# Post-layernorm transformer block with causal attention and top-2 mixture of experts

A Trainium2 kernel in raw Bass, and a series of changes to it. Each change is traced through the code, then its result is given.

The kernel walks `SEQS` sequences in four steps each, numbered `d = n * QUADS + q`, and each step handles two pairs of heads. PE writes scores and transposed probabilities to `ps_s`, Q and K projections to `ps_a`, and V projections and attention outputs to `ps_b` and `ps_f`. ACT and DVE take maxima and exponentials and copy PSUM into SBUF buffers such as `pt`, `v` and `ot`, while Pool splits outputs into high and low parts, normalises rows and scatters tokens to expert queues by indirect DMA. A second loop of `NJ` steps runs the expert layers on those queues. Every engine has its own program, and counting semaphores such as `pt_first_ready`, `o_ready` and `ot_done` order them.

## The inputs

The reference program's inputs, by name, type and shape:

~~~text
L0_attn_x: float32 [32, 256, 128]
L0_attn_Wq: float32 [16, 128, 64]
L0_attn_Wk: float32 [16, 128, 64]
L0_attn_Wv: float32 [16, 128, 64]
L0_attn_bq: float32 [16, 64]
L0_attn_bk: float32 [16, 64]
L0_attn_bv: float32 [16, 64]
L0_attn_Wo: float32 [1024, 128]
L0_attn_bo: float32 [128]
L0_ffn_gamma: float32 [128]
L0_ffn_beta: float32 [128]
L0_ffn_router_w: float32 [8, 128]
L0_ffn_W1: float32 [8, 128, 512]
L0_ffn_W2: float32 [8, 512, 128]
~~~

## The kernel

This version passes the check below. Parts that the changes do not touch are left out, as marked.

~~~python
from contextlib import ExitStack
import concourse.bass as bass
from concourse import mybir
F32 = mybir.dt.float32
F32R = mybir.dt.float32r
BF16 = mybir.dt.bfloat16
U32 = mybir.dt.uint32
I32 = mybir.dt.int32
ALU = mybir.AluOpType
ACT = mybir.ActivationFunctionType
AX = mybir.AxisListType
P = 128
EPS = 1e-5
ROUTER_TEMP = 1.5
MASKED = -1e30
PAIRS = 8
TOP = 2
BLOCKS = 2
ROWS = BLOCKS * P
WBUFS = 4
YBUFS = 4
FIN = 4
NO_TOKEN = 1e6
def postln_block(nc, x, wq, wk, wv, bq, bk, bv, wo, bo, gamma, beta, router_wt, w1, w2, out):
    SEQS, S, D = x.shape
    TILES = S // P
    HD = wq.shape[1]
    HEADS = 2 * PAIRS
    DH = HD // HEADS
    E = router_wt.shape[1]
    HID = w1.shape[1] // E
    CH = HID // P
    assert (S, D, DH, E, CH, TILES) == (256, P, 64, PAIRS, 4, 2)
    QUADS = PAIRS // 2
    LAST = SEQS * QUADS
    SCALE = DH ** -0.5
    TOKENS = SEQS * S
    CAP = TOKENS + ROWS
    TAIL = ROWS + 3 * S
    LINE = D + 5
    TOK, SLOT, GATE, MORE, KEEP = D, D + 1, D + 2, D + 3, D + 4
    NJ = (TOP * TOKENS + E * (ROWS - 1)) // ROWS
    COUNTED = SEQS - 4
    NJ1 = -(-(TOP * COUNTED * S - E * (ROWS - 1)) // ROWS)
    STEPS_PER_EXPERT = -(-TOKENS // ROWS)
    FINS = TOKENS // P // FIN
    queue = nc.dram_tensor("queue", (E * CAP + ROWS, LINE), F32, kind="Internal").ap()
    w1_split = nc.dram_tensor("w1_split", (P, E, 2 * HID), F32, kind="Internal").ap()
    y_tok = nc.dram_tensor("y_tok", (TOP * TOKENS, D), F32, kind="Internal").ap()
    with ExitStack() as ctx:
        def sb(name, shape, dt=F32):
            return ctx.enter_context(nc.sbuf_tensor(name, shape, dt))
        def psum(name, shape):
            return ctx.enter_context(nc.psum_tensor(name, shape, F32))
        def sem(name):
            return ctx.enter_context(nc.semaphore(name))
# ... lines 57 to 288 left out
        def expert_out(j, i):
            return (ps_b if j % 2 == 0 else ps_a[:, 1])[:, i * P:(i + 1) * P]
# ... lines 291 to 294 left out
        def ranks_at(n):
            return ps_s[:, 1, 0, 384:384 + (TILES + 1) * E] if n < SEQS else ps_f[:, 384:384 + (TILES + 1) * E]
        def outputs_at(s):
            return ps_b if s % 2 == 0 or s == LAST - 1 else ps_f
        def second_v_at(count):
            return ps_b if count == SEQS * 4 else ps_f
        def projection_at():
            return ps_f[:, S:S + TILES * D].rearrange("p (i d) -> p i d", i=TILES)
        def f_sum(f):
            return ps_s[:, f // 2 % 2, f % 2, :]
        def sequences(step):
            for n in range(SEQS):
                for q in range(QUADS):
                    step(n, q, n * QUADS + q)
        MID = range(1, SEQS)
        LATE = range(2, SEQS)
# ... lines 311 to 390 left out
        def _(pool):
# ... lines 392 to 429 left out
            LINKS = 8
            def norm(n):
                link = lambda k: (n - 1) * LINKS + k
                par = (n - 1) % 2
                mean, var = mv[:, :, 0], mv[:, :, 1]
                pool.wait_ge(mv_done, n)
                pool.tensor_scalar(ln_b[:], var, 1.0 + EPS, EPS * EPS, ALU.mult, ALU.add).then_inc(ln_link, 1)
                pool.tensor_tensor(ln_negmean[:], mean, neg_one[:, 0:TILES], ALU.mult).then_inc(ln_link, 1)
                pool.tensor_tensor(ln_a[:], var, eps_sb[:, 0:TILES], ALU.add).then_inc(ln_link, 1)
                pool.wait_ge(ln_link, link(3))
                pool.tensor_tensor(ln_r12[:], ln_b[:], neg_half[:, 0:TILES], ALU.pow).then_inc(ln_link, 1)
                if n >= 3:
                    pool.wait_ge(tokens_sent[par], (n - 1 - par) * (TILES * TOP * 8))
                pool.tensor_tensor(z[:, par, :, TOK], z[:, par, :, TOK], two_seqs[:], ALU.add)
                pool.wait_ge(ln_link, link(4))
                pool.tensor_tensor(ln_shift_z[:], ln_negmean[:], ln_r12[:], ALU.mult).then_inc(ln_link, 1)
                pool.wait_ge(ln_link, link(5))
                for i in range(TILES):
                    ins = pool.tensor_scalar(z[:, par, i, 0:D], res[:, i, :], ln_r12[:, i:i + 1],
                                             ln_shift_z[:, i:i + 1], ALU.mult, ALU.add)
                ins.then_inc(z_done, 1)
                pool.tensor_tensor(ln_r1[:], ln_a[:], neg_half[:, 0:TILES], ALU.pow).then_inc(ln_link, 1)
                pool.tensor_tensor(ln_br[:], ln_b[:], ln_r12[:], ALU.mult).then_inc(ln_link, 1)
                pool.wait_ge(ln_link, link(6))
                pool.tensor_tensor(ln_r1neg[:], ln_r1[:], neg_two[:], ALU.mult).then_inc(ln_link, 1)
                pool.wait_ge(ln_link, link(8))
                pool.tensor_tensor(z[:, par, :, KEEP], ln_br[:], ln_r1neg[:], ALU.mult).then_inc(keep_done, 1)
            def slots(n):
                pool.wait_ge(ranks_done, n - 1)
                for i in range(TILES):
                    ins = pool.tensor_tensor(slot_part[:, i], chosen[:, i],
                                             slot_if[:, i].unsqueeze(1).to_broadcast([P, TOP, E]), ALU.mult)
                ins.then_inc(slot_part_done, 1)
                pool.wait_ge(slot_part_done, n - 1)
                half = slot_part[:].rearrange("p i k (a e) -> p (i k) a e", a=2)
                pool.tensor_tensor(slot_four[:], half[:, :, 0], half[:, :, 1], ALU.add).then_inc(slot_link, 1)
                pool.wait_ge(slot_link, (n - 2) * 2 + 1)
                half = slot_four[:].rearrange("p k (a e) -> p k a e", a=2)
                pool.tensor_tensor(slot_two[:], half[:, :, 0], half[:, :, 1], ALU.add).then_inc(slot_link, 1)
                pool.wait_ge(slot_link, (n - 2) * 2 + 2)
                pool.tensor_tensor(slot_f[:].rearrange("p i k -> p (i k)"), slot_two[:, :, 0], slot_two[:, :, 1], ALU.add
                                   ).then_inc(slot_f_done, 1)
                pool.wait_ge(slot_f_done, n - 1)
                if n >= 4:
                    pool.wait_ge(tokens_sent[n % 2], (n - 2 - n % 2) * (TILES * TOP * 8))
                pool.tensor_copy(slot_now[:, n % 2, :], slot_f[:].rearrange("p i k -> p (i k)"))
                pool.wait_ge(z_done, n - 1)
                pool.tensor_copy(z[:, n % 2, :, SLOT], slot_f[:, :, 1])
                pool.wait_ge(gates_done, n - 1)
                pool.tensor_copy(z[:, n % 2, :, GATE], gates[:, :, 0])
                pool.tensor_tensor(z[:, n % 2, :, MORE], gates[:, :, 1], gates[:, :, 0], ALU.subtract
                                   ).then_inc(slots_done, 1)
            def send_tokens(n, i):
                par = n % 2
                if i == 0:
                    pool.wait_ge(slots_done, n - 1)
                    pool.wait_ge(keep_done, n - 1)
                    if n == SEQS - 1:
                        pool.wait_ge(tails_zeroed, 16 * E)
                for k in range(TOP):
                    col = i * TOP + k
                    pool.indirect_dma_start(
                        queue, bass.IndirectOffsetOnAxis(ap=slot_now[:, par, col:col + 1], axis=0),
                        z[:, par, i, :], None).then_inc(tokens_sent[par], 16)
            def rest_of_w1(e):
                pool.wait_ge(w1_hi_done, e + 1)
                if e >= 2:
                    pool.wait_ge(w1_stored[e % 2], e // 2 * 16)
                pool.tensor_tensor(w1_part[:, e % 2, 1].bitcast(F32R), w1_raw[:, e], w1_part[:, e % 2, 0], ALU.subtract
                                  ).then_inc(w1_lo_done, 1)
            def residual_input(n):
                pool.wait_ge(bo_done, 1)
                if n >= 2:
                    pool.wait_ge(res_done, n - 1)
                pool.wait_ge(x_loaded[(n - 1) % 2], ((n - 1) // 2 + 1) * 16)
                for i in range(TILES):
                    ins = pool.tensor_tensor(xb[:, i, :], x_raw[:, (n - 1) % 2, i, :], bo_sb[:], ALU.add)
                ins.then_inc(xb_done, 1)
            def round_outputs(s):
                m, first = s // QUADS, s % QUADS * 2
                pool.wait_ge(ot_done, s + 1)
                if m >= 1:
                    pool.wait_ge(out_half_ready, 2 * m - (1 if first < 4 else 0))
                pool.tensor_copy(ot_hi[:, first:first + 2, :], ot[:, s % 2]).then_inc(ot_hi_done, 1)
            def rest_of_outputs(s):
                first = s % QUADS * 2
                pool.wait_ge(ot_hi_done, s + 1)
                pool.tensor_tensor(ot_lo[:, first:first + 2, :], ot[:, s % 2], ot_hi[:, first:first + 2, :].bitcast(F32),
                                   ALU.subtract).then_inc(ot_lo_done, 1)
            def split_projection():
                pool.wait_ge(wo_loaded, 16)
                pool.tensor_copy(wo_hi[:], wo_sb[:]).then_inc(wo_hi_done, 1)
                pool.wait_ge(wo_hi_done, 1)
                pool.tensor_tensor(wo_lo[:], wo_sb[:], wo_hi[:].bitcast(F32), ALU.subtract).then_inc(wo_lo_done, 1)
            def step(n, q, d):
                if q in (0, 2) and n in MID:
                    round_outputs(d - 4)
                    pool.wait_ge(scores_ready, d * 2 + 1)
                    rest_of_outputs(d - 4)
                    round_outputs(d - 3)
                    rest_of_outputs(d - 3)
                if q == 0 and n - 1 in LATE:
                    slots(n - 1)
                    send_tokens(n - 1, 0)
                if q == 1 and n in MID:
                    pool.wait_ge(scores_ready, d * 2 + 1)
                    residual_input(n)
                if q == 1 and n - 1 in LATE:
                    send_tokens(n - 1, 1)
                if q == 3 and 2 <= n <= E + 1:
                    pool.wait_ge(scores_ready, d * 2 + 1)
                    rest_of_w1(n - 2)
                if q == 3 and n in MID:
                    norm(n)
            pool.wait_ge(small_loaded, 16 * 5)
            split_projection()
            sequences(step)
            for s in range(LAST - 4, LAST - 2):
                round_outputs(s)
                rest_of_outputs(s)
            slots(SEQS - 1)
            send_tokens(SEQS - 1, 0)
            for s in range(LAST - 2, LAST):
                round_outputs(s)
                rest_of_outputs(s)
            residual_input(SEQS)
            send_tokens(SEQS - 1, 1)
            norm(SEQS)
            slots(SEQS)
            for i in range(TILES):
                send_tokens(SEQS, i)
            for j in range(NJ):
                if j == 9:
                    slots(SEQS + 1)
                    for i in range(TILES):
                        send_tokens(SEQS + 1, i)
                pool.wait_ge(m_dest_done, j + 1)
                pool.wait_ge(m_rows_done, j + 1)
                for i in range(BLOCKS):
                    pool.indirect_dma_start(
                        y_tok, bass.IndirectOffsetOnAxis(ap=m_dest[:, j % (2 * YBUFS), i:i + 1], axis=0),
                        m_y[:, j % YBUFS, i, :], None, bounds_check=TOP * TOKENS - 1, oob_is_err=False
                    ).then_inc(m_y_sent[j % YBUFS], 16)
            for f in range(FINS):
                par = f % 2
# ... lines 575 to 581 left out
        def _(act):
# ... lines 583 to 586 left out
            def evacuate_qk(d, pair):
                c = d % QUADS * 2 + pair
                act.wait_ge(qk_ready, d * 2 + pair + 1)
                act.activation(qk[:, pair, 0, :], ps_a[:, pair, 0:S], ACT.Identity, bias=bq_sb[:, c:c + 1])
                act.activation(qk[:, pair, 1, :], ps_a[:, pair, S:2 * S], ACT.Identity, bias=bk_sb[:, c:c + 1]
                               ).then_inc(qk_done, 1)
            def evacuate_second_v(count, half):
                act.wait_ge(v_ready, count)
                act.activation(v[:, 1, half * 512:(half + 1) * 512], second_v_at(count)[:], ACT.Copy).then_inc(v_second_done, 1)
            def exponentials(d, pair, h):
                row = probs[:, d % 2, pair, h, :]
                act.wait_ge(wide_max_done, d * 4 + pair * 2 + h + 1)
                act.activation(row[:, 0:2 * P], row[:, 0:2 * P], ACT.Exp, scale=-1.0,
                               bias=neg_max[:, pair, h, 0:1], accum_out=sums[:, d % 2, pair, h, 0:1])
                act.wait_ge(max_done, d * 4 + pair * 2 + h + 1)
                act.activation(row[:, 2 * P:3 * P], row[:, 2 * P:3 * P], ACT.Exp, scale=-1.0,
                               bias=neg_max[:, pair, h, 1:2], accum_out=sums[:, d % 2, pair, h, 1:2]
                               ).then_inc(exp_done, 1)
            act.wait_ge(xt_ready, 1)
            act.activation(xt_hi[:, 0, :], ps_f[:, 0:S], ACT.Copy).then_inc(xt_hi_done, 1)
            def round_weights(half, i):
                cols = slice(half * 512, (half + 1) * 512)
                act.wait_ge(attn_w_loaded[half * 3 + i], 16)
                act.activation(wqkv_hi[:, i, cols], wqkv_raw[:, i, cols], ACT.Copy, scale=SCALE if i == 0 else 1.0
                               ).then_inc(attn_w_hi, 1)
            for i in range(3):
# ... lines 613 to 620 left out
            def router_exponentials(n):
                act.wait_ge(r_diff_done, n - 1)
                act.activation(r_exp[:], r_diff[:], ACT.Exp, scale=1.0 / ROUTER_TEMP).then_inc(r_exp_done, 1)
            def copy_outputs(s):
                act.wait_ge(o_ready, s + 1)
                if s >= 2:
                    act.wait_ge(ot_lo_done, s - 1)
                act.activation(ot[:, s % 2].rearrange("p c t -> p (c t)"), outputs_at(s)[:], ACT.Copy
                               ).then_inc(ot_done, 1)
            def copy_projection(n):
                act.wait_ge(out_half_ready, 2 * n)
                if n >= 2:
                    act.wait_ge(proj_ready, n - 1)
                act.activation(out_t[:], ps_f[:, 0:S], ACT.Copy).then_inc(out_t_done, 1)
            def round_input(n):
                act.wait_ge(xt_ready, n + 2)
                act.activation(xt_hi[:, (n + 1) % 2, :], ps_b[:, 0:S], ACT.Copy).then_inc(xt_hi_done, 1)
            def first_pt(d):
                act.wait_ge(pt_first_ready, d)
                act.activation(pt[:, (d - 1) % 2, 0], ps_s[:, 0, :, 0:3 * P], ACT.Copy).then_inc(pt_first_done, 1)
            def step(n, q, d):
                if q == 1 and n in LATE:
                    router_exponentials(n)
                if d < LAST:
                    for h in range(2):
                        exponentials(d, 0, h)
                if q == 2 and n + 1 < SEQS:
                    round_input(n)
                if q == 0 and n in MID:
                    evacuate_second_v(n * 4, 1)
                if d == LAST - 1:
                    copy_outputs(d - 3)
                if d < LAST:
                    for h in range(2):
                        exponentials(d, 1, h)
                if d >= 3 and q in (1, 3) and d < LAST - 1:
                    copy_outputs(d - 3)
                if d == LAST - 1:
                    copy_outputs(d - 2)
                if d == LAST - 1:
                    first_pt(d)
                    act.wait_ge(zt_ready, n)
                    act.activation(xnt[:], ps_f[:, 0:S], ACT.Identity, scale=gamma_sb[:, 0:1],
                                   bias=beta_sb[:, 0:1]).then_inc(xnt_done, 1)
                if q == 3 and 1 <= n < SEQS - 1:
                    act.wait_ge(zt_ready, n)
                    act.activation(xnt[:].rearrange("p (i t) -> p i t", i=TILES), ps_s[:, 1, :, 3 * P:4 * P],
                                   ACT.Identity, scale=gamma_sb[:, 0:1], bias=beta_sb[:, 0:1]).then_inc(xnt_done, 1)
                if d + 1 < LAST:
                    evacuate_qk(d + 1, 0)
                if 1 <= d < LAST - 1 and q < 3:
                    first_pt(d)
                if q == 2 and n in MID:
                    copy_projection(n)
                if d + 1 < LAST:
                    evacuate_qk(d + 1, 1)
                if q == 3 and d < LAST - 1:
                    act.wait_ge(pt_second_ready, d)
                    act.activation(pt[:, (d - 1) % 2, 1], ps_s[:, 1, :, 0:3 * P], ACT.Copy).then_inc(pt_second_done, 1)
                if 3 <= d < LAST - 1 and q in (1, 3):
                    copy_outputs(d - 2)
                if q == 2 and n == SEQS - 1:
                    evacuate_second_v(n * 4 + 4, 1)
                if q == 3 and 1 <= n <= E:
                    e = n - 1
                    act.wait_ge(w1_loaded, 16)
                    if e >= 2:
                        act.wait_ge(w1_stored[e % 2], e // 2 * 16)
                    act.activation(w1_part[:, e % 2, 0].bitcast(F32R), w1_raw[:, e], ACT.Copy).then_inc(w1_hi_done, 1)
                if q == 0 and n < SEQS:
                    evacuate_second_v(n * 4 + 2, 0)
            sequences(step)
            def affine(j):
                act.wait_ge(m_xt_ready, j + 1)
                if j >= 2:
                    act.wait_ge(m_xlo_done, j - 1)
                    act.wait_ge(m_z_ready, (j - 1) * 2)
                act.activation(m_xf[:, j % 2, :], ps_a[:, 0, 0:ROWS], ACT.Identity, scale=gamma_sb[:, 0:1],
                               bias=beta_sb[:, 0:1]).then_inc(m_xnt_done, 1)
                act.wait_ge(m_xnt_done, j + 1)
                act.activation(m_xhi[:, j % 2, :], m_xf[:, j % 2, :], ACT.Copy).then_inc(m_xhi_done, 1)
            def keep(j):
                act.wait_ge(m_scale_done, j + 1)
                if j >= 3:
                    act.wait_ge(m_rows_done, j - 2)
                for i in range(BLOCKS):
                    ins = act.activation(m_keep[:, j % 3, i, :], m_x[:, j % WBUFS, i, 0:D], ACT.Copy,
                                         scale=m_scale[:, j % 2, i:i + 1])
                ins.then_inc(m_keep_done, 1)
            affine(0)
            copy_outputs(LAST - 2)
            first_pt(LAST)
            copy_outputs(LAST - 1)
            router_exponentials(SEQS)
            for j in range(NJ):
                if 1 <= j < NJ - 1:
                    affine(j + 1)
                for half in range(2):
                    act.wait_ge(m_z_ready, j * 2 + half + 1)
                    if j >= 1:
                        act.wait_ge(m_h_done, (j - 1) * 2 + half + 1)
                    act.activation(m_tanh[:, 2 * half:2 * half + 2, :], ps_s[:, half, :, 0:ROWS], ACT.Tanh, scale=0.5
                                   ).then_inc(m_tanh_done, 1)
                if j == 0:
# ... lines 725 to 728 left out
                if j == 3:
                    act.wait_ge(zt_ready, SEQS)
                    act.activation(xnt[:], ps_f[:, 0:S], ACT.Identity, scale=gamma_sb[:, 0:1],
                                   bias=beta_sb[:, 0:1]).then_inc(xnt_done, 1)
                if j == 5:
                    router_exponentials(SEQS + 1)
# ... lines 735 to 742 left out
        def _(dve):
            def rest_of_weights(half, i):
                cols = slice(half * 512, (half + 1) * 512)
                dve.wait_ge(attn_w_hi, half * 3 + i + 1)
                if i == 0:
                    ins = dve.scalar_tensor_tensor(out=wqkv_lo[:, 0, cols], in0=wqkv_raw[:, 0, cols], scalar=SCALE,
                                                   in1=wqkv_hi[:, 0, cols].bitcast(F32), op0=ALU.mult, op1=ALU.subtract)
                else:
                    ins = dve.tensor_tensor(wqkv_lo[:, i, cols], wqkv_raw[:, i, cols], wqkv_hi[:, i, cols].bitcast(F32),
                                            ALU.subtract)
                ins.then_inc(attn_w_lo, 1)
            def rest_of_xt(count, par):
                dve.wait_ge(xt_hi_done, count)
                dve.tensor_tensor(xt_lo[:, par, :], (ps_f if count == 1 else ps_b)[:, 0:S], xt_hi[:, par, :].bitcast(F32), ALU.subtract
                                  ).then_inc(xt_lo_done, 1)
            dve.wait_ge(bq_loaded, 16)
# ... lines 759 to 785 left out
            def first_table(part):
                if part == 0:
                    link(dve.tensor_tensor(t_used[:], t_count[:].unsqueeze(2).to_broadcast([P, E, STEPS_PER_EXPERT]),
                                           step_rows[:].unsqueeze(1).to_broadcast([P, E, STEPS_PER_EXPERT]), ALU.is_ge))
                if part == 1:
                    link(dve.tensor_reduce(t_steps[:], t_used[:], AX.X, ALU.add))
                if part == 2:
                    cumulate(t_steps[:])
                    link(dve.tensor_scalar(t_jump[:], t_steps[:], -float(ROWS), float(CAP), ALU.mult, ALU.add))
                if part == 3:
                    past_experts(0, NJ1)
                if part == 4:
                    count_experts(0, NJ1)
                if part == 5:
                    find_offsets(0, NJ1)
                    link(dve.scalar_tensor_tensor(out=t_row[:, 0:NJ1], in0=step_no[:, 0:NJ1], scalar=float(ROWS),
                                                  in1=t_offset[:, 0:NJ1], op0=ALU.mult, op1=ALU.add))
                if part == 6:
                    dve.tensor_scalar(tab_w[:, 0:NJ1], t_expert[0:1, 0:NJ1], float(E - 1), float(HID), ALU.min, ALU.mult)
                    dve.tensor_scalar(tab_e[:, 0:NJ1], t_expert[0:1, 0:NJ1], float(E - 1), None, ALU.min)
                    dve.tensor_scalar(tab_x[:, 0:NJ1], t_row[0:1, 0:NJ1], float(E * CAP), None, ALU.min
                                      ).then_inc(first_table_done, 1)
# ... lines 808 to 902 left out
            def statistics(n):
                dve.wait_ge(res_done, n)
                for i in range(TILES):
                    ins = dve.bn_stats(stats[:, i, :], res[:, i, :])
                ins.then_inc(stats_done, 1)
# ... lines 908 to 922 left out
            def router_difference(n):
# ... lines 924 to 927 left out
                dve.tensor_tensor(r_diff[:], logits, r_negmax[:].unsqueeze(2).to_broadcast([P, TILES, E]),
                                  ALU.add).then_inc(r_diff_done, 1)
            def places(n):
                dve.wait_ge(ranks_ready, n - 1)
# ... lines 932 to 938 left out
            def second_pt(d):
                dve.wait_ge(pt_second_ready, d)
                dve.tensor_copy(pt[:, (d - 1) % 2, 1], ps_s[:, 1, :, 0:3 * P]).then_inc(pt_second_done, 1)
            def residual(n):
                dve.wait_ge(proj_ready, n)
                dve.wait_ge(xb_done, n)
                if n >= 2:
                    dve.wait_ge(z_done, n - 1)
                dve.tensor_tensor(res[:], projection_at(), xb[:], ALU.add).then_inc(res_done, 1)
            def step(n, q, d):
# ... lines 949 to 954 left out
                if d < LAST:
# ... lines 956 to 960 left out
                    if q == 0 and n in MID:
                        evacuate_first_v(n * 4 - 1, 1)
                    if q == 0 and n in LATE:
                        router_difference(n)
                    if q == 2 and n in LATE:
                        places(n)
                    if q == 1 and n in LATE:
                        reciprocals(d, 0)
                        find_top(n)
# ... lines 970 to 977 left out
                        scale(d, 1, 1)
                    else:
                        normalise(d, 0)
                if q == 2 and n + 1 < SEQS:
                    rest_of_xt(n + 2, (n + 1) % 2)
                if q == 2 and n == SEQS - 1:
                    evacuate_first_v(n * 4 + 3, 1)
                if n in (SEQS - 3, SEQS - 2):
                    keep_counts(n, q)
                if n == 0 and q == 1:
                    dve.wait_ge(bo_ready, 1)
                    dve.tensor_tensor(bo_sb[:], ps_f[:, 0:D], bo_sb[:], ALU.add).then_inc(bo_done, 1)
                if d == 0:
                    rest_of_weights(1, 0)
                    rest_of_weights(1, 1)
                if d == 1:
                    rest_of_weights(1, 2)
                if d == LAST - 1 or (q in (0, 2) and n >= 1):
                    second_pt(d)
                if d < LAST and not (q == 1 and n in LATE):
                    normalise(d, 1)
                if q == 2 and n in MID:
                    residual(n)
                    statistics(n)
                if q == 3 and d < LAST - 1:
                    dve.wait_ge(pt_first_ready, d)
                    dve.tensor_copy(pt[:, (d - 1) % 2, 0], ps_s[:, 0, :, 0:3 * P]).then_inc(pt_first_done, 1)
                elif 1 <= d < LAST - 1 and (q == 1 or n == 0):
                    second_pt(d)
                if SEQS - 2 <= n and d < LAST - 1:
                    first_table(d - (SEQS - 2) * QUADS)
                if q == 0 and n in MID:
                    evacuate_first_v(n * 4 + 1, 0)
            sequences(step)
            def destinations(j):
                dve.wait_ge(m_x_loaded[j % WBUFS], (j // WBUFS + 1) * 16)
                line = m_x[:, j % WBUFS]
                dve.scalar_tensor_tensor(out=m_second[:, j % 2, :], in0=line[:, :, SLOT], scalar=t_row[:, j:j + 1],
                                         in1=row_no[:], op0=ALU.subtract, op1=ALU.is_equal
                                         ).then_inc(m_second_done, 1)
                dve.wait_ge(m_second_done, j + 1)
                if j >= 2 * YBUFS:
                    dve.wait_ge(m_y_sent[j % YBUFS], (j // YBUFS - 1) * BLOCKS * 16)
                dve.scalar_tensor_tensor(out=m_dest[:, j % (2 * YBUFS), :], in0=m_second[:, j % 2, :], scalar=float(TOKENS),
                                         in1=line[:, :, TOK], op0=ALU.mult, op1=ALU.add).then_inc(m_dest_done, 1)
                if j >= 2:
# ... lines 1024 to 1052 left out
            for j in range(NJ):
# ... lines 1054 to 1058 left out
                for half in range(2):
# ... lines 1060 to 1062 left out
                    dve.scalar_tensor_tensor(out=m_h[:, j % 2, 2 * half:2 * half + 2, :],
                                             in0=m_tanh[:, 2 * half:2 * half + 2, :], scalar=1.0,
                                             in1=ps_s[:, half, :, 0:ROWS], op0=ALU.add, op1=ALU.mult
                                             ).then_inc(m_h_done, 1)
                if j == 0:
# ... lines 1068 to 1105 left out
        def _(pe):
# ... lines 1107 to 1119 left out
            def v_projection(par, half, tile, dst):
                toks, cols = slice(tile * P, (tile + 1) * P), slice(half * 512, (half + 1) * 512)
                product(dst[:], split_terms(xt_hi[:, par, toks], xt_lo[:, par, toks], wqkv_hi[:, 2, cols],
                                             wqkv_lo[:, 2, cols])).then_inc(v_ready, 1)
            def scores(pair):
                for h in range(2):
                    r = slice(h * DH, (h + 1) * DH)
                    pe.matmul(ps_s[:, pair, h, 0:2 * P], qk[r, pair, 0, P:2 * P], qk[r, pair, 1, :], start=True, stop=True)
                for h in range(2):
                    r = slice(h * DH, (h + 1) * DH)
                    ins = pe.matmul(ps_s[:, pair, h, 2 * P:3 * P], qk[r, pair, 0, 0:P], qk[r, pair, 1, 0:P], start=False,
                                    stop=True, skip_group_check=True)
                ins.then_inc(scores_ready, 1)
            def attention_output(s, pair):
                c, dst_bank = s % QUADS * 2 + pair, outputs_at(s)
                for k, dst, src in ((0, slice(0, 2 * P), slice(0, 2 * P)), (1, slice(P, 2 * P), slice(2 * P, 3 * P))):
                    for h in range(2):
                        r = slice(h * DH, (h + 1) * DH)
                        cols = slice(pair * S + dst.start, pair * S + dst.stop)
                        ins = pe.matmul(dst_bank[r, cols], v[:, k, c * P + h * DH:c * P + (h + 1) * DH],
                                        pt[:, s % 2, pair, h, src],
                                        start=(k == 0), stop=(k == 1), skip_group_check=True)
                return ins
            def transpose_probs(buf, pair):
                for h in range(2):
                    for dst, src in ((0, 2 * P), (P, 0), (2 * P, P)):
                        ins = pe.transpose(ps_s[:, pair, h, dst:dst + P], probs[:, buf, pair, h, src:src + P], ident[:])
                return ins
            def first_transposes(d):
                pe.wait_ge(probs_done, d * 2 - 1)
                pe.wait_ge(max_done, min(d * 4 + 2, LAST * 4))
                transpose_probs((d - 1) % 2, 0).then_inc(pt_first_ready, 1)
            def router_logits(n):
                for i in range(TILES):
                    ins = pe.matmul(logits_at(n)[:, i * E:(i + 1) * E], xnt[:, i * P:(i + 1) * P],
                                    rw_sb[:], start=True, stop=True)
                ins.then_inc(logits_ready, 1)
# ... lines 1157 to 1184 left out
            def transpose_input(n):
                for i in range(TILES):
                    ins = pe.transpose((ps_f if n == 0 else ps_b)[:, i * P:(i + 1) * P], x_raw[:, n % 2, i, :], ident[:])
                ins.then_inc(xt_ready, 1)
            def transpose_x(j):
# ... lines 1190 to 1192 left out
                for i in range(BLOCKS):
                    ins = pe.transpose(ps_a[:, 0, i * P:(i + 1) * P], m_x[:, j % WBUFS, i, 0:D], ident[:])
                ins.then_inc(m_xt_ready, 1)
            def first_half_of_v(n):
                if n == 0:
                    pe.wait_ge(attn_w_lo, 3)
                    pe.wait_ge(xt_lo_done, 1)
                else:
                    pe.wait_ge(v_first_done, n * 2)
                v_projection(n % 2, 0, 0, ps_b)
            def rest_of_first_half_of_v(n):
                if n >= 1:
                    pe.wait_ge(v_second_done, n * 2)
                v_projection(n % 2, 0, 1, ps_f)
            def second_half_of_v(n):
                pe.wait_ge(ot_done, n * QUADS + 1)
                if n == 0:
                    pe.wait_ge(attn_w_lo, 6)
                v_projection(n % 2, 1, 0, ps_b)
                pe.wait_ge(ot_done, n * QUADS + 2)
                v_projection(n % 2, 1, 1, ps_f)
            def outputs(s):
                pe.wait_ge(pt_first_done, s + 1)
                pe.wait_ge(pt_second_done, s + 1)
                for pair in range(2):
                    ins = attention_output(s, pair)
                ins.then_inc(o_ready, 1)
            def next_input(n):
                if n == 0:
                    pe.wait_ge(v_first_done, 1)
                else:
                    pe.wait_ge(ot_done, n * QUADS - 1)
                pe.wait_ge(x_loaded[(n + 1) % 2], ((n + 1) // 2 + 1) * 16)
                transpose_input(n + 1)
            def step(n, q, d):
                first_pair = lambda: qk_projection((d + 1) // QUADS % 2, (d + 1) % QUADS * 2, 0)
                second_pair = lambda: qk_projection((d + 1) // QUADS % 2, (d + 1) % QUADS * 2 + 1, 1)
                def second_transposes():
                    pe.wait_ge(max_done, min(d * 4 + 4, LAST * 4))
                    pe.wait_ge(probs_done, d * 2)
                    transpose_probs((d - 1) % 2, 1).then_inc(pt_second_ready, 1)
                for pair in range(2):
                    pe.wait_ge(qk_done, d * 2 + pair + 1)
                    if d >= 2:
                        pe.wait_ge((pt_first_done, pt_second_done)[pair], d - 1)
                    scores(pair)
                if q == 0:
                    if n >= 1:
                        second_half_of_v(n - 1)
                    else:
                        first_half_of_v(0)
                    first_pair()
                    if n in LATE:
                        pe.wait_ge(xnt_done, n - 1)
                        pe.wait_ge(max_done, d * 4 + 4)
                        router_logits(n)
                    if n >= 1:
                        first_transposes(d)
                        if n in LATE:
                            pe.wait_ge(r_diff_done, n - 1)
                        second_transposes()
                    second_pair()
                    if n >= 1:
                        first_half_of_v(n)
                    rest_of_first_half_of_v(n)
                if q == 1:
                    if n >= 1:
                        pe.wait_ge(v_first_done, n * 2 + 1)
                        pe.wait_ge(v_second_done, n * 2)
                        outputs(d - 3)
                        pe.wait_ge(v_second_done, n * 2 + 1)
                        outputs(d - 2)
                    else:
                        pe.wait_ge(v_second_done, 1)
                        pe.wait_ge(wo_loaded, 16)
                        pe.wait_ge(bv_wide_done, 1)
                        product(ps_f[:, 0:D], [(bv_wide[:, c, :], wo_sb[:, c, :]) for c in range(PAIRS)]
                                ).then_inc(bo_ready, 1)
                        pe.wait_ge(attn_w_lo, 5)
                    first_pair()
                    first_transposes(d)
                    second_transposes()
                    second_pair()
                if q == 2:
                    if n < SEQS - 1:
                        next_input(n)
                    else:
                        pe.wait_ge(ot_done, n * QUADS - 1)
                        v_projection(n % 2, 1, 0, ps_b)
                    first_pair()
                    if n >= 1:
                        output_projection(n, 0)
                    if n in LATE:
                        pe.wait_ge(r_diff_done, n - 1)
                        pe.wait_ge(chosen_any_done, n - 1)
                        pe.wait_ge(max_done, d * 4 + 4)
                        ranks(n)
                    first_transposes(d)
                    if n in LATE:
                        pe.wait_ge(ranks_done, n - 1)
                    second_transposes()
                    if n >= 1:
                        output_projection(n, 1)
                    second_pair()
                    if n >= 1:
                        transpose_projection(n)
# ... lines 1299 to 1301 left out
                if q == 3:
                    if n == SEQS - 1:
                        pe.wait_ge(v_second_done, n * 2 + 2)
                    else:
                        pe.wait_ge(xt_lo_done, n + 2)
                    outputs(d - 3)
                    if n == 0:
                        pe.wait_ge(bo_done, 1)
                    else:
                        pe.wait_ge(res_done, n)
                    outputs(d - 2)
                    if n < SEQS - 1:
                        first_pair()
                    if 1 <= n < SEQS - 1:
                        pe.wait_ge(z_done, n)
                        pe.wait_ge(max_done, d * 4 + 4)
                        for i in range(TILES):
                            ins = pe.transpose(ps_s[:, 1, i, 3 * P:4 * P], z[:, (n - 1) % 2, i, 0:D], ident[:])
                        ins.then_inc(zt_ready, 1)
                    first_transposes(d)
                    if n < SEQS - 1:
                        second_pair()
                    if 1 <= n < SEQS - 1:
                        pe.wait_ge(xnt_done, n)
                    second_transposes()
                    if n == SEQS - 1:
                        pe.wait_ge(z_done, n)
                        pe.wait_ge(ot_done, LAST - 2)
                        for i in range(TILES):
                            ins = pe.transpose(ps_f[:, i * P:(i + 1) * P], z[:, (n - 1) % 2, i, 0:D], ident[:])
                        ins.then_inc(zt_ready, 1)
                        transpose_x(0)
            pe.wait_ge(consts_ready, 1)
            pe.wait_ge(x_loaded[0], 16)
            def keep_clock(dst, count):
                for i in range(count):
                    pe.matmul(dst, ident[:], ident[:], start=True, stop=True)
            transpose_input(0)
            keep_clock(ps_b[:, 0:P], 6)
            pe.wait_ge(xt_lo_done, 1)
            pe.wait_ge(attn_w_lo, 2)
            qk_projection(0, 0, 0)
            qk_projection(0, 1, 1)
            sequences(step)
            def hidden(j, chunks=range(CH)):
# ... lines 1347 to 1349 left out
                for c in chunks:
                    if j >= 1 and c % 2 == 0:
                        pe.wait_ge(m_h_done, (j - 1) * 2 + c // 2 + 1)
                    hi, lo = (m_w1[:, j % WBUFS, k, c * P:(c + 1) * P].bitcast(F32R) for k in range(2))
                    ins = product(ps_s[:, c // 2, c % 2, 0:ROWS],
                                  split_terms(hi, lo, m_xhi[:, j % 2, :], m_xlo[:, j % 2, :]))
                    if c % 2 == 1:
                        ins.then_inc(m_z_ready, 1)
            def second_layer(j):
                if j in (0, NJ1):
                    pe.wait_ge(first_table_done if j == 0 else table_done, 1)
                return pe.value_load(tab_w[0:1, j:j + 1], min_val=0, max_val=(E - 1) * HID)
            def output(j, col):
# ... lines 1363 to 1374 left out
            pe.wait_ge(ot_done, LAST - 3)
            outputs(LAST - 2)
            pe.wait_ge(max_done, LAST * 4)
            pe.wait_ge(probs_done, LAST * 2 - 1)
            pe.wait_ge(xnt_done, SEQS - 1)
            transpose_probs((LAST - 1) % 2, 0).then_inc(pt_first_ready, 1)
            router_logits(SEQS)
            pe.wait_ge(probs_done, LAST * 2)
            transpose_probs((LAST - 1) % 2, 1).then_inc(pt_second_ready, 1)
            pe.wait_ge(pt_first_done, LAST)
            hidden(0, range(0, 2))
            pe.wait_ge(ot_done, LAST - 1)
            outputs(LAST - 1)
            hidden(0, range(2, CH))
            col = second_layer(0)
            for j in range(NJ):
# ... lines 1391 to 1405 left out
                if j == 4:
                    pe.wait_ge(xnt_done, SEQS)
                    router_logits(SEQS + 1)
                if j == 7:
                    pe.wait_ge(r_diff_done, SEQS)
                    pe.wait_ge(chosen_any_done, SEQS)
                    ranks(SEQS + 1)
# ... lines 1413 to 1417 left out
                if j == 2:
                    pe.wait_ge(r_diff_done, SEQS - 1)
                    pe.wait_ge(chosen_any_done, SEQS - 1)
                    pe.wait_ge(res_done, SEQS)
# ... lines 1422 to 1432 left out
def kernel(L0_attn_x, L0_attn_Wq, L0_attn_Wk, L0_attn_Wv, L0_attn_bq, L0_attn_bk, L0_attn_bv, L0_attn_Wo,
# ... lines 1434 to 1456 left out
    for name, a in ins.items():
        a = np.ascontiguousarray(a)
        arrays["in_" + name] = a
        args.append(nc.dram_tensor("in_" + name, a.shape, mybir.dt.from_np(a.dtype), kind="ExternalInput").ap())
    shape = arrays["in_x"].shape
    out = nc.dram_tensor("out_x", shape, F32, kind="ExternalOutput").ap()
# ... lines 1463 to 1466 left out
~~~

## The check

Each version is built for the chip and then run in the instruction-level simulator with its race detector on. The run must end, and the outputs must be finite and agree with the reference within bounds. A version can fail by a data race (a PSUM bank conflict among them), a semaphore race, a deadlock, NaN or inf, wrong values, a read of memory that it has not written, or a refusal by the build. The simulator fills memory that was never written with NaN and refuses most reads of bytes that still belong to an earlier tile.

## Change 1, to the kernel above

~~~diff
--- before.py
+++ after.py
@@ -1208,6 +1208,8 @@
                 pe.wait_ge(ot_done, n * QUADS + 1)
                 if n == 0:
                     pe.wait_ge(attn_w_lo, 6)
+                else:
+                    pe.wait_ge(xnt_done, n)
                 v_projection(n % 2, 1, 0, ps_b)
                 pe.wait_ge(ot_done, n * QUADS + 2)
                 v_projection(n % 2, 1, 1, ps_f)
@@ -1242,6 +1244,8 @@
                     else:
                         first_half_of_v(0)
                     first_pair()
+                    if n >= 1:
+                        first_transposes(d)
                     if n in LATE:
                         pe.wait_ge(xnt_done, n - 1)
                         pe.wait_ge(max_done, d * 4 + 4)
~~~

The change makes `second_half_of_v` wait on `xnt_done` for every sequence after the first, and places a `first_transposes(d)` call before the `router_logits` block at `q == 0`. Two things are to be checked: whether `pt_first_ready` rises once per `d`, so that `first_pt(d)` reads a finished and undisturbed `ps_s[:, 0]`, and whether the `xnt_done` count awaited is reached without work queued behind that wait.

`first_transposes(d)` writes six transposes into `ps_s[:, 0]`, columns `0:3 * P` of both heads, and its last one increments `pt_first_ready`. At `d` = 1, 2 and 3 it is called once each, which gives 3. At `n` = 1, `q` = 0, `d` is 4: the new call raises the count to 4. The old call under its own `if n >= 1:` remains, so PE repeats the six writes and raises it to 5.

ACT's `first_pt(4)` waits for 4, which the first call meets, and then reads `ps_s[:, 0, :, 0:3 * P]`. `LATE` starts at 2, so nothing stands between the two calls, and the second only awaits `probs_done` of 7 and `max_done` of 18 again. No line holds it for `pt_first_done` of 4. PE's second writes and ACT's read meet in the same banks with no order. The count also stays one ahead for `first_pt(5)`, but the clash at `d` = 4 comes first.

The `xnt_done` wait is harmless: `second_half_of_v(m)` runs at `q == 0` of sequence `m + 1`, and PE passed `pe.wait_ge(xnt_done, n)` with `n` equal to `m` at `q == 3` before.

Verdict: it fails with a data race.

Result: the version failed with a data race.

~~~text
PsumBankConflict: PSUM bank conflict (core 0): Activation READ(ps_s) and the earlier PE WRITE(ps_s) both use PSUM bank 0, partitions 0-31, and nothing orders them: the earlier instruction is PE instruction #197 and engine Activation is only synchronized with PE instructions through #194. Two engines may not access one 2048-byte PSUM bank within the same 32-partition quadrant at the same time, reads included and whether or not their bytes overlap (here partitions 0-127 on PE and 0-127 on Activation): the bank is one single-ported RAM per partition and the hardware does not arbitrate. On trn2 the NEFF runs to completion and NRT reports TRAINIUM_NC_ERROR_TYPE_PSUM_COLLISION (NRT_EXEC_COMPLETED_WITH_ERR, code 1004), a colliding read can return corrupted data and a colliding Activation or DVE write is mostly dropped; measured for every pairing of a PE write, an Activation read or write and a DVE read or write in one block, clean across quadrants and across banks. Order the two with a semaphore wait, or put them on different banks. (neuron-cc's scheduler fences such pairs, in a pass concourse does not run; Tile serializes the accesses to each PSUM bank.)
[cut]
~~~

## Change 2, to the kernel above

This one passes the check and is taken as given; a later change starts from it.

~~~diff
--- before.py
+++ after.py
@@ -541,19 +541,18 @@
                     rest_of_w1(n - 2)
                 if q == 3 and n in MID:
                     norm(n)
+                if q == 3 and n == SEQS - 1:
+                    slots(n)
+                    for i in range(TILES):
+                        send_tokens(n, i)
             pool.wait_ge(small_loaded, 16 * 5)
             split_projection()
             sequences(step)
-            for s in range(LAST - 4, LAST - 2):
+            for s in range(LAST - 4, LAST):
                 round_outputs(s)
                 rest_of_outputs(s)
-            slots(SEQS - 1)
-            send_tokens(SEQS - 1, 0)
-            for s in range(LAST - 2, LAST):
-                round_outputs(s)
-                rest_of_outputs(s)
-            residual_input(SEQS)
-            send_tokens(SEQS - 1, 1)
+                if s == LAST - 3:
+                    residual_input(SEQS)
             norm(SEQS)
             slots(SEQS)
             for i in range(TILES):
@@ -1319,11 +1318,11 @@
                             ins = pe.transpose(ps_s[:, 1, i, 3 * P:4 * P], z[:, (n - 1) % 2, i, 0:D], ident[:])
                         ins.then_inc(zt_ready, 1)
                     first_transposes(d)
-                    if n < SEQS - 1:
-                        second_pair()
                     if 1 <= n < SEQS - 1:
                         pe.wait_ge(xnt_done, n)
                     second_transposes()
+                    if n < SEQS - 1:
+                        second_pair()
                     if n == SEQS - 1:
                         pe.wait_ge(z_done, n)
                         pe.wait_ge(ot_done, LAST - 2)
~~~

## Change 3, to the kernel above

~~~diff
--- before.py
+++ after.py
@@ -1260,8 +1260,6 @@
                         pe.wait_ge(v_first_done, n * 2 + 1)
                         pe.wait_ge(v_second_done, n * 2)
                         outputs(d - 3)
-                        pe.wait_ge(v_second_done, n * 2 + 1)
-                        outputs(d - 2)
                     else:
                         pe.wait_ge(v_second_done, 1)
                         pe.wait_ge(wo_loaded, 16)
@@ -1272,6 +1270,9 @@
                     first_pair()
                     first_transposes(d)
                     second_transposes()
+                    if n >= 1:
+                        pe.wait_ge(v_second_done, n * 2 + 1)
+                        outputs(d - 2)
                     second_pair()
                 if q == 2:
                     if n < SEQS - 1:
~~~

The change moves PE's `outputs(d - 2)` at `q == 1`, with its `v_second_done` wait, from before `first_pair` to between `second_transposes` and `second_pair`. Two things are to be checked: whether `pt[:, (d - 2) % 2]`, `v` and `ps_f` are still in the state `outputs(d - 2)` needs at its new place, and whether nothing PE awaits before it depends on the `o_ready` increment it makes.

At `q == 1` `d` is `4 * n + 1`, so `outputs(d - 2)` reads `pt[:, 1]` and writes `ps_f`. The transposes now ahead of it feed `first_pt(d)` and `second_pt(d)`, which write `pt[:, 0]`. `pt[:, 1]` is rewritten only after `pt_first_ready` or `pt_second_ready` reaches `d + 1`, from later PE instructions, and the Trainium skill's TensorE page says matmuls complete in program order. Its `v` columns are `768:1024`; the next projections into that half are issued at `q == 2` or in the next sequence. `ps_f` held the projection that `evacuate_second_v(n * 4 + 2, 0)` reads; the wait for `v_second_done` of `n * 2 + 1` moved along. `first_pair` fills `ps_a`, and the transposes fill `ps_s`.

The increment takes `o_ready` to `d - 1`, awaited by `copy_outputs(d - 2)`, ACT's last call of the step. Before it PE needs `max_done` of `d * 4 + 4`, which `exponentials(d, 1, 1)` awaits earlier on ACT; `probs_done` of `d * 2`, from `normalise(d - 1, 1)`; and `v_second_done`, from the end of ACT's step `d - 1`. The `pt` counts of `d - 1` were awaited before `scores`. No circle forms.

Verdict: it passes the check.

Result: the version passed the check.

## Change 4, on top of change 2

~~~diff
--- before.py
+++ after.py
@@ -652,7 +652,7 @@
                 if d < LAST:
                     for h in range(2):
                         exponentials(d, 1, h)
-                if d >= 3 and q in (1, 3) and d < LAST - 1:
+                if d >= 3 and q == 1:
                     copy_outputs(d - 3)
                 if d == LAST - 1:
                     copy_outputs(d - 2)
@@ -667,15 +667,14 @@
                                    ACT.Identity, scale=gamma_sb[:, 0:1], bias=beta_sb[:, 0:1]).then_inc(xnt_done, 1)
                 if d + 1 < LAST:
                     evacuate_qk(d + 1, 0)
-                if 1 <= d < LAST - 1 and q < 3:
+                if 1 <= d < LAST - 1:
                     first_pt(d)
                 if q == 2 and n in MID:
                     copy_projection(n)
                 if d + 1 < LAST:
                     evacuate_qk(d + 1, 1)
                 if q == 3 and d < LAST - 1:
-                    act.wait_ge(pt_second_ready, d)
-                    act.activation(pt[:, (d - 1) % 2, 1], ps_s[:, 1, :, 0:3 * P], ACT.Copy).then_inc(pt_second_done, 1)
+                    copy_outputs(d - 3)
                 if 3 <= d < LAST - 1 and q in (1, 3):
                     copy_outputs(d - 2)
                 if q == 2 and n == SEQS - 1:
@@ -998,10 +997,7 @@
                 if q == 2 and n in MID:
                     residual(n)
                     statistics(n)
-                if q == 3 and d < LAST - 1:
-                    dve.wait_ge(pt_first_ready, d)
-                    dve.tensor_copy(pt[:, (d - 1) % 2, 0], ps_s[:, 0, :, 0:3 * P]).then_inc(pt_first_done, 1)
-                elif 1 <= d < LAST - 1 and (q == 1 or n == 0):
+                if 1 <= d < LAST - 1 and (q in (1, 3) or n == 0):
                     second_pt(d)
                 if SEQS - 2 <= n and d < LAST - 1:
                     first_table(d - (SEQS - 2) * QUADS)
@@ -1234,6 +1230,8 @@
                     pe.wait_ge(qk_done, d * 2 + pair + 1)
                     if d >= 2:
                         pe.wait_ge((pt_first_done, pt_second_done)[pair], d - 1)
+                    if pair == 1 and q == 1 and n in LATE:
+                        pe.wait_ge(r_diff_done, n - 1)
                     scores(pair)
                 if q == 0:
                     if n >= 1:
@@ -1241,14 +1239,13 @@
                     else:
                         first_half_of_v(0)
                     first_pair()
+                    if n >= 1:
+                        first_transposes(d)
                     if n in LATE:
                         pe.wait_ge(xnt_done, n - 1)
                         pe.wait_ge(max_done, d * 4 + 4)
                         router_logits(n)
                     if n >= 1:
-                        first_transposes(d)
-                        if n in LATE:
-                            pe.wait_ge(r_diff_done, n - 1)
                         second_transposes()
                     second_pair()
                     if n >= 1:
~~~

The change swaps which engines copy the `pt` halves at `q == 3`, delays ACT's `copy_outputs(d - 3)` there, issues `first_transposes` before `router_logits`, and moves the `r_diff_done` wait to `scores(1)`. Two things are to be checked: whether `second_transposes` at `q == 0` can safely run before `router_difference` has read its logits, and whether `pt_first_done`, `pt_second_done` and `ot_done` reach every awaited count without a circular wait.

`router_logits` first awaits `max_done` of `d * 4 + 4`, which covers pair 1, and both the old and the new `r_diff_done` wait stand before a PE write of `ps_s[:, 1]`: `logits_at` is left out, but these waits place the logits there, beside the columns `0:3 * P` that transposes use. Take `n` = 2, `d` = 8. PE issues `router_logits(2)`, then `second_transposes`, whose waits are `max_done` of 36, already passed, and `probs_done` of 16, from `normalise(7, 1)` in DVE's step 7. Neither follows `router_difference(2)`, which DVE runs in step 8. The moved wait for `r_diff_done` of 1 is first reached at `d` = 9.

PE therefore writes `ps_s[:, 1]` while DVE may be reading logits from it. The Trainium skill's PSUM page states that a TensorE write and a VectorE read in one bank and quadrant collide even at disjoint columns.

The copy counts do close. `first_pt` and `second_pt` each run once per `d`, and `copy_outputs` once per `s`. At `q == 3` ACT's delayed `copy_outputs(d - 3)` follows `evacuate_qk(d + 1, 1)`, and PE issues that `second_pair` before `second_half_of_v` awaits `ot_done`. The unordered logits read is the fault.

Verdict: it fails with a data race.

Result: the version failed with a data race.

~~~text
PsumBankConflict: PSUM bank conflict (core 0): DVE READ(ps_s) and the earlier PE WRITE(ps_s) both use PSUM bank 2, partitions 0-31, and nothing orders them: the earlier instruction is PE instruction #401 and engine DVE is only synchronized with PE instructions through #398. Two engines may not access one 2048-byte PSUM bank within the same 32-partition quadrant at the same time, reads included and whether or not their bytes overlap (here partitions 0-127 on PE and 0-127 on DVE): the bank is one single-ported RAM per partition and the hardware does not arbitrate. On trn2 the NEFF runs to completion and NRT reports TRAINIUM_NC_ERROR_TYPE_PSUM_COLLISION (NRT_EXEC_COMPLETED_WITH_ERR, code 1004), a colliding read can return corrupted data and a colliding Activation or DVE write is mostly dropped; measured for every pairing of a PE write, an Activation read or write and a DVE read or write in one block, clean across quadrants and across banks. Order the two with a semaphore wait, or put them on different banks. (neuron-cc's scheduler fences such pairs, in a pass concourse does not run; Tile serializes the accesses to each PSUM bank.)
[cut]
~~~
